# A change to a kernel

A Trainium2 kernel in raw Bass. Each change is traced through the code before it is run; then its result is given, and at the end why.

## The inputs

From the reference program:

~~~python
kernel_name = 'mk_cond_resid_d1_seqx_r4_2e2794'
_drawn_inputs = setup_inputs
def setup_inputs(seed: int=0):
    np.random.seed(seed)
    _w = jnp.asarray
    def _rec_inputs():
        import jax
        import jax.numpy as jnp
        _rk = jax.random.key(seed)
        x = 8.748e-05 + 1 * jax.random.normal(jax.random.fold_in(_rk, 1), (16, 256, 512), jnp.float32)
        _lenS = 256 - jax.random.randint(jax.random.fold_in(_rk, 7), (16,), 0, max(1, 256 // 4) + 1, jnp.int32)
        _lenS2 = 256 - jax.random.randint(jax.random.fold_in(_rk, 8), (16,), 0, max(1, 256 // 4) + 1, jnp.int32)
        cond_2048 = -9.80646e-05 + 1.00041 * jax.random.normal(jax.random.fold_in(_rk, 11), (16, 512), jnp.float32)
        return (x, cond_2048)
    x, cond_2048 = _rec_inputs()
    def _L0_cond_setup():
        import jax, jax.numpy as jnp
        import numpy as np
        DT = 0.01
        EPSILON = 0.08
        ALPHA = 0.7
        BETA = 0.8
        CLAMP = 20.0
        B, T, N = (64, 128, 512)
        def _derivative(q, p, drive, coupling, bias):
            i_couple = jnp.tanh(q) @ coupling.T
            dq = q - q ** 3 / 3.0 - p + drive + i_couple + bias
            dp = EPSILON * (q + ALPHA - BETA * p)
            return (dq, dp)
        def _rk4_step(q, p, drive, coupling, bias):
            dq1, dp1 = _derivative(q, p, drive, coupling, bias)
            dq2, dp2 = _derivative(q + 0.5 * DT * dq1, p + 0.5 * DT * dp1, drive, coupling, bias)
            dq3, dp3 = _derivative(q + 0.5 * DT * dq2, p + 0.5 * DT * dp2, drive, coupling, bias)
            dq4, dp4 = _derivative(q + DT * dq3, p + DT * dp3, drive, coupling, bias)
            q_next = q + DT / 6.0 * (dq1 + 2 * dq2 + 2 * dq3 + dq4)
            p_next = p + DT / 6.0 * (dp1 + 2 * dp2 + 2 * dp3 + dp4)
            q_next = jnp.clip(q_next, -CLAMP, CLAMP)
            p_next = jnp.clip(p_next, -CLAMP, CLAMP)
            return (q_next, p_next)
        key = jax.random.key(seed)
        k1, k2, k3, k4 = jax.random.split(key, 4)
        return {'q0': jax.random.normal(k1, (B, N), dtype=jnp.float32), 'p0': jax.random.normal(k2, (B, N), dtype=jnp.float32), 'input_drive_seq': jax.random.normal(k3, (B, T, N), dtype=jnp.float32), 'coupling': jax.random.normal(k4, (N, N), dtype=jnp.float32) * 0.01, 'bias': jnp.zeros((N,), dtype=jnp.float32)}
    _L0_cond_all = _L0_cond_setup()
    _L0_cond_in = {k: v for k, v in _L0_cond_all.items() if k in ('coupling', 'bias')}
    del _L0_cond_all
    return {'x': x, 'cond_2048': cond_2048, 'L0_cond_coupling': _L0_cond_in['coupling'], 'L0_cond_bias': _L0_cond_in['bias']}
def setup_inputs(seed=0):
    import zlib
    import numpy as np
    out = dict(_drawn_inputs(seed))
    spreads = {'L0_cond_bias': (0.0, 0.1)}
    factors = {}
    for name, (base, spread) in spreads.items():
        noise = np.random.default_rng([zlib.crc32(name.encode()), seed]).standard_normal(out[name].shape)
        drawn = base * np.exp(spread * noise) if base else spread * noise
        out[name] = jnp.asarray(drawn.astype(out[name].dtype))
    for name, factor in factors.items():
        out[name] = (out[name] * factor).astype(out[name].dtype)
    return out
~~~

## The kernel

This version passes the check below.

~~~python
import concourse.bass as bass
from concourse import mybir
from contextlib import ExitStack
fp32 = mybir.dt.float32
fp16 = mybir.dt.float16
u32 = mybir.dt.uint32
ALU = mybir.AluOpType
ACT = mybir.ActivationFunctionType
AX = mybir.AxisListType
DT, EPSILON, ALPHA, BETA, CLAMP = 0.01, 0.08, 0.7, 0.8, 20.0
LO = 2048.0
H3 = [0.5 * DT, DT, DT / 6]
H_OF = [0, 0, 1, 2]
G_TIMES = [H3[m] / H3[0] for m in H_OF]
ONE_THIRD, TWO_THIRDS = 11184810 / 2.0 ** 25, 11184811 / 2.0 ** 24
def build(nc, x, cond, coupling, bias, out):
    B, T, N = x.shape
    P = 128
    J = N // P
    F = J * B
    K = 4
    CH = 8
    NCH = T // CH
    ROWS = B * CH
    SG = K * CH
    JJ = P // ROWS
    YJ = J // JJ
    x_chunks = x.rearrange("b (c t) n -> c b t n", t=CH)
    out_chunks = out.rearrange("b (c t) (h jj n) -> c jj b t h n", t=CH, jj=JJ, n=P)
    ctx = ExitStack()
    with ctx:
        def sb(name, shape, dt=fp32):
            return ctx.enter_context(nc.sbuf_tensor(name, shape, dt))
        def bank(name):
            return ctx.enter_context(nc.psum_tensor(name, [P, 512], fp32))
        def sem(name):
            return ctx.enter_context(nc.semaphore(name))
        ident = sb("ident", [P, P])
        c_nat = sb("c_nat", [P, J, N])
        w_scaled = sb("w_scaled", [P, N])
        w_rest = sb("w_rest", [P, N])
        w_hi = sb("w_hi", [P, J, N], fp16)
        w_lo = sb("w_lo", [P, J, N], fp16)
        c_top = sb("c_top", [P, 4])
        inv_s = sb("inv_s", [P, 1])
        s_up = sb("s_up", [P, 1])
        scales = sb("scales", [P, 4])
        bounds = sb("bounds", [P, 2])
        cond_nat = sb("cond_nat", [B, N])
        bias_nat = sb("bias_nat", [J, P])
        bias3 = sb("bias3", [P, 3, F])
        x_nat = sb("x_nat", [ROWS, N])
        x_t = sb("x_t", [P, CH, F])
        x3 = sb("x3", [P, 3, F])
        drive3 = sb("drive3", [P, 3, F])
        y_t = sb("y_t", [P, F * CH])
        y_nat = sb("y_nat", [P, YJ, P])
        q_in = sb("q_in", [P, K, F])
        q0 = sb("q0", [P, F])
        p_in = sb("p_in", [P, K, F])
        p_new = sb("p_new", [P, F])
        t_hilo = sb("t_hilo", [P, J, 2, B], fp16)
        t_full = sb("t_full", [P, F])
        spare = sb("spare", [P, 16])
        t_lo_top = sb("t_lo_top", [P, 2])
        q_sq = sb("q_sq", [P, F])
        cubic = sb("cubic", [P, F])
        q_drive = sb("q_drive", [P, 2, F])
        base = sb("base", [P, K, F])
        pre = sb("pre", [P, K, F])
        part = sb("part", [P, F])
        leak = sb("leak", [P, K, F])
        alpha3 = sb("alpha3", [P, 3, F])
        p_off = sb("p_off", [P, 2, F])
        base_last = sb("base_last", [P, F])
        slope0 = sb("slope0", [P, F])
        dq = sb("dq", [P, F])
        dq_third = sb("dq_third", [P, F])
        q_middle = sb("q_middle", [P, F])
        q_last = sb("q_last", [P, F])
        thirds = sb("thirds", [P, F])
        pool_spare = sb("pool_spare", [P, CH])
        leak_twice = sb("leak_twice", [P, 2, F])
        leak_sum = sb("leak_sum", [P, 4, F])
        q_true = sb("q_true", [P, F])
        g_banks = [bank(f"g_ps{i}") for i in range(4)]
        g_ps = [[g_banks[2 * odd + h][:, 0:F].rearrange("p (j part b) -> p j part b", j=J // 2, part=2)
                 for h in range(2)] for odd in range(2)]
        wt_ps = g_banks[0:2]
        x_ps = bank("x_ps")[:, 0:F * CH]
        y_ps = bank("y_ps")[:, 0:YJ * P].rearrange("p (h n) -> p h n", n=P)
        setup_ps = bank("setup_ps")[:, 0:F + J]
        ident_zeroed, ident_ready = sem("ident_zeroed"), sem("ident_ready")
        coupling_in, cond_in, bias_in = sem("coupling_in"), sem("cond_in"), sem("bias_in")
        top_of_rows, top_of_all, setup_chain = sem("top_of_rows"), sem("top_of_all"), sem("setup_chain")
        weights_turned, weights_taken = sem("weights_turned"), sem("weights_taken")
        setup_turned, bias_ready, scales_ready = sem("setup_turned"), sem("bias_ready"), sem("scales_ready")
        x_in, x_turned = sem("x_in"), sem("x_turned")
        y_turned, y_out_ready, y_stored = sem("y_turned"), sem("y_out_ready"), sem("y_stored")
        x_next, drive_ready, q_clipped, p_clipped = sem("x_next"), sem("drive_ready"), sem("q_clipped"), sem("p_clipped")
        p_off_ready, q_drive_ready, q_unscaled = sem("p_off_ready"), sem("q_drive_ready"), sem("q_unscaled")
        y_done, sum_chain, q_middle_ready, leaks_summed = (sem("y_done"), sem("sum_chain"), sem("q_middle_ready"),
                                                         sem("leaks_summed"))
        q_last_ready = sem("q_last_ready")
        base_ready, p1_ready, slope_ready, p_summed = sem("base_ready"), sem("p1_ready"), sem("slope_ready"), sem("p_summed")
        leak_ready, sq_ready, cubic_ready, pre_ready = (sem("leak_ready"), sem("sq_ready"), sem("cubic_ready"),
                                                        sem("pre_ready"))
        q_ready, th_hi, th_full, th_lo = ([sem(f"{name}{h}") for h in range(2)]
                                          for name in ("q_ready", "th_hi", "th_full", "th_lo"))
        coupled, part_ready = ([sem(f"{name}{h}") for h in range(2)] for name in ("coupled", "part_ready"))
        HJ, HF = J // 2, F // 2
        def half(t, h):
            return t[:, h * HF:(h + 1) * HF].rearrange("p (j b) -> p j b", j=HJ)
        def over_chunks(eng, body):
            body(0, True, False)
            with eng.Fori(1, NCH - 1) as i:
                body(i, False, False)
            body(NCH - 1, False, True)
        block = ctx.enter_context(nc.Block())
        @block.sync
        def _(sp):
            sp.dma_start(c_nat[:, :, :], coupling.rearrange("(j p) m -> p j m", p=P)).then_inc(coupling_in, 16)
            sp.dma_start(cond_nat[:, :], cond).then_inc(cond_in, 16)
            sp.dma_start(bias_nat[:, :], bias.rearrange("(j p) -> j p", p=P)).then_inc(bias_in, 16)
            sp.dma_start(x_nat[:, :], x_chunks[0]).then_inc(x_in, 16)
            def chunk(i, first, last):
                if not last:
                    sp.wait_ge(x_turned, i + 1)
                if not first:
                    store(i - 1)
                    sp.wait_ge(y_stored, 16 * JJ * i)
                if not last:
                    sp.dma_start(x_nat[:, :], x_chunks[i + 1]).then_inc(x_in, 16)
            def store(c):
                sp.wait_ge(y_out_ready, c + 1)
                for jj in range(JJ):
                    sp.dma_start(out_chunks[c, jj], y_nat[jj * ROWS:(jj + 1) * ROWS, :, :]).then_inc(y_stored, 16)
            over_chunks(sp, chunk)
            store(NCH - 1)
            sp.wait_ge(y_stored, 16 * JJ * NCH)
        @block.tensor
        def _(pe):
            pe.wait_ge(ident_ready, 1)
            pe.wait_ge(cond_in, 16)
            for j in range(J):
                pe.transpose(setup_ps[:, j * B:(j + 1) * B], cond_nat[:, j * P:(j + 1) * P], ident[0:B, 0:B])
            pe.wait_ge(bias_in, 16)
            pe.transpose(setup_ps[:, F:F + J], bias_nat[:, :], ident[0:J, 0:J]).then_inc(setup_turned, 1)
            pe.wait_ge(coupling_in, 16)
            for k in range(J):
                if k >= 2:
                    pe.wait_ge(weights_taken, k - 1)
                for j in range(J):
                    last = pe.transpose(wt_ps[k % 2][:, j * P:(j + 1) * P], c_nat[:, j, k * P:(k + 1) * P], ident[:, :])
                last.then_inc(weights_turned, 1)
            def turn_x(c):
                for j in range(J):
                    last = pe.transpose(x_ps[:, j * ROWS:(j + 1) * ROWS], x_nat[:, j * P:(j + 1) * P],
                                        ident[0:ROWS, 0:ROWS])
                last.then_inc(x_turned, 1)
            def turn_y(c):
                pe.wait_ge(y_done, CH * (c + 1))
                for h in range(YJ):
                    last = pe.transpose(y_ps[:, h, :], y_t[:, h * P:(h + 1) * P], ident[:, :])
                last.then_inc(y_turned, 1)
            pe.wait_ge(x_in, 16)
            turn_x(0)
            pe.wait_ge(weights_taken, J)
            def block_products(odd, j, k, w, out_cols, t_cols, start=False, stop=False):
                return pe.matmul(g_ps[odd][j // HJ][:, j % HJ, out_cols, :], w[:, k, j * P:(j + 1) * P], t_hilo[:, k, t_cols, :],
                                 start=start, stop=stop, skip_group_check=True)
            def couple(n, odd, x_load=None):
                for h in range(2):
                    pe.wait_ge(th_hi[h], n + 1)
                    for j in range(J):
                        for k in range(h * HJ, (h + 1) * HJ):
                            block_products(odd, j, k, w_lo, 1, 0, start=(j % HJ == 0 and k == 0))
                for h in range(2):
                    pe.wait_ge(th_lo[h], n + 1)
                    for jh in range(2):
                        if jh == 1 and h == 0 and x_load is not None:
                            pe.wait_ge(x_in, 16 * (x_load + 1))
                        for j in range(jh * HJ, (jh + 1) * HJ):
                            for k in range(h * HJ, (h + 1) * HJ):
                                last = block_products(odd, j, k, w_hi, slice(0, 2), slice(0, 2), stop=(k == J - 1))
                        if h == 1:
                            last.then_inc(coupled[jh], 1)
            def chunk(i, first, last):
                for s in range(CH):
                    for k in range(K):
                        if s == CH - 1 and k == 1 and not last:
                            couple(SG * i + K * s + k, k % 2, x_load=i + 1)
                        else:
                            couple(SG * i + K * s + k, k % 2)
                        if s == 0 and k == 2 and not first:
                            turn_y(i - 1)
                        if s == CH - 1 and k == 1 and not last:
                            turn_x(i + 1)
            over_chunks(pe, chunk)
            turn_y(NCH - 1)
        @block.scalar
        def _(act):
            act.preload_act_table(ACT.Tanh)
            act.wait_ge(scales_ready, 1)
            scale_regs = []
            for m in range(4):
                reg = act.alloc_register(f"scale{m}")
                act.reg_load(reg, scales[0:1, m:m + 1].bitcast(u32))
                scale_regs.append(reg)
            one_over_s, s_h = scale_regs[0], scale_regs[1:]
            def take_x(step, s):
                src = x_ps[:, s:F * CH:CH]
                act.copy(x_t[:, s, :], src)
                for m in range(3):
                    last = act.activation(x3[:, m, :], src, ACT.Copy, scale=s_h[m])
                last.then_inc(x_next, 1)
            act.wait_ge(x_turned, 1)
            take_x(0, 0)
            def tanh_parts(n, k, step):
                for h in range(2):
                    act.wait_ge(q_ready[h], n + 1)
                    act.activation(t_hilo[:, h * HJ:(h + 1) * HJ, 0, :], half(q_in[:, k, :], h), ACT.Tanh,
                                   scale=one_over_s).then_inc(th_hi[h], 1)
                    act.activation(t_full[:, h * HF:(h + 1) * HF], q_in[:, k, h * HF:(h + 1) * HF], ACT.Tanh,
                                   scale=one_over_s).then_inc(th_full[h], 1)
                if k == 0:
                    act.wait_ge(q_clipped, step + 1)
                act.activation(q_sq[:, :], q0[:, :] if k == 0 else q_in[:, k, :], ACT.Square,
                               scale=one_over_s).then_inc(sq_ready, 1)
                if k == 0:
                    act.activation(q_true[:, :], q0[:, :], ACT.Copy, scale=one_over_s).then_inc(q_unscaled, 1)
            def chunk(i, first, last):
                for s in range(CH):
                    for k in range(K):
                        step = CH * i + s
                        tanh_parts(SG * i + K * s + k, k, step)
                        if k == 2 and not (last and s == CH - 1):
                            act.wait_ge(drive_ready, step + 1)
                            if s == CH - 1:
                                act.wait_ge(x_turned, i + 2)
                            take_x(step + 1, (s + 1) % CH)
                        if s == 0 and k == 3 and not first:
                            take_y(i - 1)
            def take_y(c):
                act.wait_ge(y_turned, c + 1)
                act.copy(y_nat[:, :, :], y_ps[:, :, :]).then_inc(y_out_ready, 1)
            over_chunks(act, chunk)
            act.wait_ge(y_stored, 16 * JJ * (NCH - 1))
            act.wait_ge(q_clipped, T + 1)
            act.activation(q_true[:, :], q0[:, :], ACT.Copy, scale=one_over_s).then_inc(q_unscaled, 1)
            take_y(NCH - 1)
        LINKS = 7
        @block.gpsimd
        def _(pool):
            nc.gpsimd.memset(ident[:, :], 0.0).then_inc(ident_zeroed, 1)
            pool.wait_ge(ident_zeroed, 1)
            nc.gpsimd.affine_select(out=ident[:, :], in_=ident[:, :], compare_op=ALU.not_equal, fill=1.0, base=0,
                                    pattern=[[-1, P]], channel_multiplier=1).then_inc(ident_ready, 1)
            pool.wait_ge(top_of_rows, 1)
            nc.gpsimd.partition_all_reduce(c_top[:, 3:4], c_top[:, 2:3], P, bass.bass_isa.ReduceOp.max).then_inc(top_of_all, 1)
            pool.wait_ge(bias_ready, 1)
            def add_bias(step):
                pool.wait_ge(x_next, step + 1)
                pool.tensor_tensor(drive3[:, :, :], x3[:, :, :], bias3[:, :, :], ALU.add).then_inc(drive_ready, 1)
            add_bias(0)
            def finish_step(step, s):
                pool.wait_ge(q_unscaled, step + 2)
                pool.tensor_tensor(y_t[:, s:F * CH:CH], q_true[:, :], x_t[:, s, :], ALU.add).then_inc(y_done, 1)
            def chunk(i, first, last):
                for s in range(CH):
                    step = CH * i + s
                    n = SG * i + K * s
                    links = [0]
                    def link(ins):
                        links[0] += 1
                        ins.then_inc(sum_chain, 1)
                        return LINKS * step + links[0]
                    def add(dst, a, b):
                        return pool.tensor_tensor(dst, a, b, ALU.add)
                    def less(dst, a, b):
                        return pool.tensor_tensor(dst, a, b, ALU.subtract)
                    pool.wait_ge(p_clipped, step + 1)
                    add(p_off[:, :, :], p_in[:, 0, :].unsqueeze(1).broadcast_to([P, 2, F]),
                        alpha3[:, 0:2, :]).then_inc(p_off_ready, 1)
                    pool.wait_ge(q_clipped, step + 1)
                    pool.wait_ge(drive_ready, step + 1)
                    add(q_drive[:, :, :], drive3[:, 0:2, :],
                        q0[:, :].unsqueeze(1).broadcast_to([P, 2, F])).then_inc(q_drive_ready, 1)
                    pool.wait_ge(leak_ready, n + 1)
                    link(add(leak_sum[:, 0, :], leak[:, 0, :], alpha3[:, 2, :]))
                    if not (first and s == 0):
                        finish_step(step - 1, (s - 1) % CH)
                    pool.wait_ge(q_ready[1], n + 2)
                    moved = link(less(dq[:, :], q_in[:, 1, :], q0[:, :]))
                    pool.wait_ge(sum_chain, moved)
                    third = link(pool.tensor_tensor(dq_third[:, :], dq[:, :], thirds[:, :], ALU.mult))
                    pool.wait_ge(sum_chain, third)
                    add(q_middle[:, :], dq_third[:, :], drive3[:, 2, :]).then_inc(q_middle_ready, 1)
                    pool.wait_ge(leak_ready, n + 2)
                    twice = link(add(leak_twice[:, 0, :], leak[:, 1, :], leak[:, 1, :]))
                    pool.wait_ge(sum_chain, twice)
                    link(add(leak_sum[:, 1, :], leak_twice[:, 0, :], leak_sum[:, 0, :]))
                    pool.wait_ge(leak_ready, n + 3)
                    twice = link(add(leak_twice[:, 1, :], leak[:, 2, :], leak[:, 2, :]))
                    pool.wait_ge(sum_chain, twice)
                    twice = link(add(leak_sum[:, 2, :], leak_twice[:, 1, :], leak_sum[:, 1, :]))
                    pool.wait_ge(sum_chain, twice)
                    if not (last and s == CH - 1):
                        add_bias(step + 1)
                    pool.wait_ge(leak_ready, n + 4)
                    add(leak_sum[:, 3, :], leak[:, 3, :], leak_sum[:, 2, :]).then_inc(leaks_summed, 1)
                    if not (last and s == CH - 1):
                        pool.wait_ge(p_summed, step + 1)
                        add(pool_spare[:, s:s + 1], bounds[:, 0:1], bounds[:, 1:2])
                        pool.tensor_scalar(p_in[:, 0, :], p_new[:, :], bounds[:, 0:1], bounds[:, 1:2], ALU.min,
                                           ALU.max).then_inc(p_clipped, 1)
                    assert links[0] == LINKS
            over_chunks(pool, chunk)
            finish_step(T - 1, CH - 1)
        @block.vector
        def _(dve):
            links = [0]
            def link(ins):
                links[0] += 1
                ins.then_inc(setup_chain, 1)
                dve.wait_ge(setup_chain, links[0])
            dve.wait_ge(coupling_in, 16)
            link(dve.tensor_reduce(c_top[:, 0:1], c_nat[:, :, :], AX.XY, ALU.max))
            link(dve.tensor_reduce(c_top[:, 1:2], c_nat[:, :, :], AX.XY, ALU.min))
            dve.scalar_tensor_tensor(c_top[:, 2:3], c_top[:, 1:2], -1.0, c_top[:, 0:1], ALU.mult,
                                     ALU.max).then_inc(top_of_rows, 1)
            dve.wait_ge(top_of_all, 1)
            link(dve.tensor_scalar(inv_s[:, :], c_top[:, 3:4], H3[0], 2.0 ** -60, ALU.mult, ALU.max))
            link(dve.tensor_scalar(s_up[:, :].bitcast(u32), inv_s[:, :].bitcast(u32), 0x7F800000, None, ALU.bitwise_and))
            link(dve.tensor_scalar(inv_s[:, :], s_up[:, :], 2.0 ** -14, None, ALU.mult))
            link(dve.reciprocal(s_up[:, :], inv_s[:, :]))
            for m in range(3):
                link(dve.tensor_scalar(scales[:, 1 + m:2 + m], s_up[:, :], H3[m], None, ALU.mult))
            link(dve.tensor_scalar(bounds[:, 0:1], s_up[:, :], CLAMP, None, ALU.mult))
            link(dve.tensor_scalar(bounds[:, 1:2], s_up[:, :], -CLAMP, None, ALU.mult))
            dve.tensor_copy(scales[:, 0:1], inv_s[:, :]).then_inc(scales_ready, 1)
            dve.wait_ge(setup_turned, 1)
            for m in range(3):
                bias_cols = setup_ps[:, F:F + J].unsqueeze(2).broadcast_to([P, J, B])
                link(dve.tensor_scalar(bias3[:, m, :].rearrange("p (j b) -> p j b", j=J), bias_cols, scales[:, 1 + m:2 + m], None,
                                       ALU.mult))
            for m, a in enumerate((H3[0] * EPSILON * ALPHA, H3[1] * EPSILON * ALPHA, 6 * ALPHA)):
                link(dve.memset(part[:, :], a))
                link(dve.tensor_scalar(alpha3[:, m, :], part[:, :], s_up[:, 0:1], None, ALU.mult))
            link(dve.memset(thirds[:, :], 1.0 / 3.0))
            dve.tensor_scalar(p_in[:, 0, :], setup_ps[:, 0:F], s_up[:, 0:1], None, ALU.mult).then_inc(p_clipped, 1)
            dve.tensor_scalar(q_in[:, 0, :], setup_ps[:, 0:F], s_up[:, 0:1], None, ALU.mult).then_inc(bias_ready, 1)
            for k in range(J):
                dve.wait_ge(weights_turned, k + 1)
                link(dve.tensor_scalar(w_scaled[:, :], wt_ps[k % 2][:, :], H3[0], s_up[:, 0:1], ALU.mult, ALU.mult))
                link(dve.tensor_copy(w_hi[:, k, :], w_scaled[:, :]))
                link(dve.scalar_tensor_tensor(w_rest[:, :], w_hi[:, k, :], -1.0, w_scaled[:, :], ALU.mult, ALU.add))
                dve.tensor_scalar(w_lo[:, k, :], w_rest[:, :], LO, None, ALU.mult).then_inc(weights_taken, 1)
                dve.wait_ge(weights_taken, k + 1)
            for h in range(2):
                dve.sem_inc(q_ready[h], 1)
            SPARES = 16
            spares = [0]
            def clip_q(n):
                dve.wait_ge(q_ready[1], n + 1)
                dve.tensor_scalar(q0[:, :], q_in[:, 0, :], bounds[:, 0:1], bounds[:, 1:2], ALU.min,
                                  ALU.max).then_inc(q_clipped, 1)
            def split_tanh(n, h):
                carry(th_full[h], n)
                dve.tensor_tensor_reduce(t_hilo[:, h * HJ:(h + 1) * HJ, 1, :], half(t_full, h),
                                         t_hilo[:, h * HJ:(h + 1) * HJ, 0, :], LO, 0.0, ALU.subtract, ALU.max,
                                         t_lo_top[:, h:h + 1]).then_inc(th_lo[h], 1)
            def take_leak(k, q):
                dve.scalar_tensor_tensor(leak[:, k, :], p_in[:, k, :], -BETA, q, ALU.mult,
                                         ALU.add).then_inc(leak_ready, 1)
            def next_p(k):
                ins = dve.scalar_tensor_tensor(p_in[:, k + 1, :], leak[:, k, :], H3[H_OF[k]] * EPSILON,
                                               p_off[:, H_OF[k], :], ALU.mult, ALU.add)
                if k == 0:
                    ins.then_inc(p1_ready, 1)
            def less_p(k):
                on = q_last[:, :] if k == 3 else q_drive[:, H_OF[k], :]
                ins = dve.scalar_tensor_tensor(base[:, k, :], p_in[:, k, :], -H3[H_OF[k]], on, ALU.mult, ALU.add)
                if k == K - 1:
                    ins.then_inc(base_ready, 1)
            def carry(semaphore, n):
                dve.wait_ge(semaphore, n + 1)
                spares[0] = (spares[0] + 1) % SPARES
                dve.memset(spare[:, spares[0]:spares[0] + 1], 0.0)
            def take_cubic(n, q):
                dve.wait_ge(sq_ready, n + 1)
                dve.scalar_tensor_tensor(cubic[:, :], q_sq[:, :], -3.0, q, ALU.add, ALU.mult).then_inc(cubic_ready, 1)
            def take_pre(k, base_k):
                dve.scalar_tensor_tensor(pre[:, k, :], cubic[:, :], -H3[H_OF[k]] / 3.0, base_k, ALU.mult,
                                         ALU.add).then_inc(pre_ready, 1)
            def ahead(n, k, step):
                if k == 0:
                    clip_q(n)
                    carry(drive_ready, step)
                    dve.wait_ge(p_clipped, step + 1)
                    dve.scalar_tensor_tensor(slope0[:, :], p_in[:, 0, :], -H3[0], drive3[:, 0, :], ALU.mult,
                                             ALU.add).then_inc(slope_ready, 1)
                    split_tanh(n, 0)
                    dve.wait_ge(slope_ready, step + 1)
                    dve.tensor_tensor(base[:, 0, :], slope0[:, :], q0[:, :], ALU.add)
                    split_tanh(n, 1)
                    take_cubic(n, q0[:, :])
                    dve.wait_ge(p_off_ready, step + 1)
                    take_leak(k, q0[:, :])
                    dve.wait_ge(cubic_ready, n + 1)
                    take_pre(k, base[:, k, :])
                elif k == 1:
                    carry(q_drive_ready, step)
                    dve.wait_ge(leak_ready, n)
                    next_p(0)
                    dve.wait_ge(p1_ready, step + 1)
                    less_p(k)
                    split_tanh(n, 0)
                    split_tanh(n, 1)
                    take_cubic(n, q_in[:, k, :])
                    dve.wait_ge(q_ready[1], n + 1)
                    take_leak(k, q_in[:, k, :])
                    dve.wait_ge(cubic_ready, n + 1)
                    take_pre(k, base[:, k, :])
                    dve.wait_ge(leak_ready, n + 1)
                    next_p(k)
                elif k == 2:
                    less_p(k)
                    dve.wait_ge(q_ready[1], n + 1)
                    take_leak(k, q_in[:, k, :])
                    split_tanh(n, 0)
                    split_tanh(n, 1)
                    take_cubic(n, q_in[:, k, :])
                    dve.wait_ge(leak_ready, n + 1)
                    next_p(k)
                    dve.wait_ge(cubic_ready, n + 1)
                    take_pre(k, base[:, k, :])
                else:
                    dve.wait_ge(q_middle_ready, step + 1)
                    dve.scalar_tensor_tensor(q_last[:, :], q_in[:, 2, :], TWO_THIRDS, q_middle[:, :], ALU.mult,
                                             ALU.add).then_inc(q_last_ready, 1)
                    dve.wait_ge(q_ready[1], n + 1)
                    take_leak(k, q_in[:, k, :])
                    dve.wait_ge(q_last_ready, step + 1)
                    less_p(k)
                    split_tanh(n, 0)
                    dve.wait_ge(base_ready, step + 1)
                    dve.scalar_tensor_tensor(base_last[:, :], q_in[:, 3, :], ONE_THIRD, base[:, 3, :], ALU.mult,
                                             ALU.add)
                    split_tanh(n, 1)
                    take_cubic(n, q_in[:, k, :])
                    dve.wait_ge(leaks_summed, step + 1)
                    dve.scalar_tensor_tensor(p_new[:, :], leak_sum[:, 3, :], DT * EPSILON / 6.0, p_in[:, 0, :],
                                             ALU.mult, ALU.add).then_inc(p_summed, 1)
                    dve.wait_ge(cubic_ready, n + 1)
                    take_pre(k, base_last[:, :])
            def close(n, k):
                for h in range(2):
                    if h == 0:
                        carry(pre_ready, n)
                    dve.wait_ge(coupled[h], n + 1)
                    dve.scalar_tensor_tensor(half(part, h), g_ps[k % 2][h][:, :, 1, :], G_TIMES[k] / LO,
                                             half(pre[:, k, :], h), ALU.mult, ALU.add).then_inc(part_ready[h], 1)
                for h in range(2):
                    dve.wait_ge(part_ready[h], n + 1)
                    dve.scalar_tensor_tensor(half(q_in[:, (k + 1) % K, :], h), g_ps[k % 2][h][:, :, 0, :], G_TIMES[k],
                                             half(part, h), ALU.mult, ALU.add).then_inc(q_ready[h], 1)
            ahead(0, 0, 0)
            def chunk(i, first, last):
                for s in range(CH):
                    for k in range(K):
                        n = SG * i + K * s + k
                        step = CH * i + s
                        close(n, k)
                        if k < K - 1:
                            ahead(n + 1, k + 1, step)
                        elif not (last and s == CH - 1):
                            ahead(n + 1, 0, step + 1)
            over_chunks(dve, chunk)
            clip_q(K * T)
_INS = ["x", "cond_2048", "L0_cond_coupling", "L0_cond_bias"]
def kernel(**inputs):
    import numpy as _np
    import concourse.bacc as _bacc
    from concourse import mybir as _mybir
    from concourse.bass_utils import run_bass_kernel_spmd as _run
    nc = _bacc.Bacc("TRN2", target_bir_lowering=False, num_devices=1)
    arrays, args = {}, []
    for name in _INS:
        a = _np.ascontiguousarray(inputs[name])
        arrays[f"in_{name}"] = a
        args.append(nc.dram_tensor(f"in_{name}", a.shape, _mybir.dt.from_np(a.dtype), kind="ExternalInput").ap())
    shape = tuple(inputs["x"].shape)
    args.append(nc.dram_tensor("out_0", shape, _mybir.dt.float32, kind="ExternalOutput").ap())
    build(nc, *args)
    r = _run(nc, [arrays], core_ids=[0])
    return r.results[0]["out_0"]
~~~

## The check

Each version is built for the chip and then run in the instruction-level simulator with its race detector on. The run must end, and the outputs must be finite and agree with the reference within bounds. A version can fail by a data race, a semaphore race, a deadlock, NaN or inf, wrong values, a read of memory that it has not written, or a refusal by the build. The simulator fills memory that was never written with NaN and refuses most reads of bytes that still belong to an earlier tile.

## Change 1, to the kernel above

~~~diff
--- before.py
+++ after.py
@@ -81,7 +81,10 @@
         thirds = sb("thirds", [P, F])
         pool_spare = sb("pool_spare", [P, CH])
         leak_twice = sb("leak_twice", [P, 2, F])
-        leak_sum = sb("leak_sum", [P, 4, F])
+        leak_sum = sb("leak_sum", [P, 3, F])
+        p_gain = sb("p_gain", [P, F])
+        p_moved = sb("p_moved", [P, F])
+        p_most = sb("p_most", [P, F])
         q_true = sb("q_true", [P, F])
         g_banks = [bank(f"g_ps{i}") for i in range(4)]
         g_ps = [[g_banks[2 * odd + h][:, 0:F].rearrange("p (j part b) -> p j part b", j=J // 2, part=2)
@@ -99,8 +102,8 @@
         y_turned, y_out_ready, y_stored = sem("y_turned"), sem("y_out_ready"), sem("y_stored")
         x_next, drive_ready, q_clipped, p_clipped = sem("x_next"), sem("drive_ready"), sem("q_clipped"), sem("p_clipped")
         p_off_ready, q_drive_ready, q_unscaled = sem("p_off_ready"), sem("q_drive_ready"), sem("q_unscaled")
-        y_done, sum_chain, q_middle_ready, leaks_summed = (sem("y_done"), sem("sum_chain"), sem("q_middle_ready"),
-                                                         sem("leaks_summed"))
+        y_done, sum_chain, q_middle_ready, p_most_ready = (sem("y_done"), sem("sum_chain"), sem("q_middle_ready"),
+                                                         sem("p_most_ready"))
         q_last_ready = sem("q_last_ready")
         base_ready, p1_ready, slope_ready, p_summed = sem("base_ready"), sem("p1_ready"), sem("slope_ready"), sem("p_summed")
         leak_ready, sq_ready, cubic_ready, pre_ready = (sem("leak_ready"), sem("sq_ready"), sem("cubic_ready"),
@@ -249,7 +252,7 @@
             act.wait_ge(q_clipped, T + 1)
             act.activation(q_true[:, :], q0[:, :], ACT.Copy, scale=one_over_s).then_inc(q_unscaled, 1)
             take_y(NCH - 1)
-        LINKS = 7
+        LINKS = 8
         @block.gpsimd
         def _(pool):
             nc.gpsimd.memset(ident[:, :], 0.0).then_inc(ident_zeroed, 1)
@@ -305,11 +308,11 @@
                     pool.wait_ge(sum_chain, twice)
                     twice = link(add(leak_sum[:, 2, :], leak_twice[:, 1, :], leak_sum[:, 1, :]))
                     pool.wait_ge(sum_chain, twice)
+                    scaled = link(pool.tensor_tensor(p_moved[:, :], leak_sum[:, 2, :], p_gain[:, :], ALU.mult))
+                    pool.wait_ge(sum_chain, scaled)
+                    add(p_most[:, :], p_moved[:, :], p_in[:, 0, :]).then_inc(p_most_ready, 1)
                     if not (last and s == CH - 1):
                         add_bias(step + 1)
-                    pool.wait_ge(leak_ready, n + 4)
-                    add(leak_sum[:, 3, :], leak[:, 3, :], leak_sum[:, 2, :]).then_inc(leaks_summed, 1)
-                    if not (last and s == CH - 1):
                         pool.wait_ge(p_summed, step + 1)
                         add(pool_spare[:, s:s + 1], bounds[:, 0:1], bounds[:, 1:2])
                         pool.tensor_scalar(p_in[:, 0, :], p_new[:, :], bounds[:, 0:1], bounds[:, 1:2], ALU.min,
@@ -348,6 +351,7 @@
                 link(dve.memset(part[:, :], a))
                 link(dve.tensor_scalar(alpha3[:, m, :], part[:, :], s_up[:, 0:1], None, ALU.mult))
             link(dve.memset(thirds[:, :], 1.0 / 3.0))
+            link(dve.memset(p_gain[:, :], DT * EPSILON / 6.0))
             dve.tensor_scalar(p_in[:, 0, :], setup_ps[:, 0:F], s_up[:, 0:1], None, ALU.mult).then_inc(p_clipped, 1)
             dve.tensor_scalar(q_in[:, 0, :], setup_ps[:, 0:F], s_up[:, 0:1], None, ALU.mult).then_inc(bias_ready, 1)
             for k in range(J):
@@ -395,11 +399,11 @@
                                          ALU.add).then_inc(pre_ready, 1)
             def ahead(n, k, step):
                 if k == 0:
-                    clip_q(n)
                     carry(drive_ready, step)
                     dve.wait_ge(p_clipped, step + 1)
                     dve.scalar_tensor_tensor(slope0[:, :], p_in[:, 0, :], -H3[0], drive3[:, 0, :], ALU.mult,
                                              ALU.add).then_inc(slope_ready, 1)
+                    clip_q(n)
                     split_tanh(n, 0)
                     dve.wait_ge(slope_ready, step + 1)
                     dve.tensor_tensor(base[:, 0, :], slope0[:, :], q0[:, :], ALU.add)
@@ -428,6 +432,9 @@
                     less_p(k)
                     dve.wait_ge(q_ready[1], n + 1)
                     take_leak(k, q_in[:, k, :])
+                    dve.wait_ge(q_middle_ready, step + 1)
+                    dve.scalar_tensor_tensor(q_last[:, :], q_in[:, 2, :], TWO_THIRDS, q_middle[:, :], ALU.mult,
+                                             ALU.add).then_inc(q_last_ready, 1)
                     split_tanh(n, 0)
                     split_tanh(n, 1)
                     take_cubic(n, q_in[:, k, :])
@@ -436,22 +443,20 @@
                     dve.wait_ge(cubic_ready, n + 1)
                     take_pre(k, base[:, k, :])
                 else:
-                    dve.wait_ge(q_middle_ready, step + 1)
-                    dve.scalar_tensor_tensor(q_last[:, :], q_in[:, 2, :], TWO_THIRDS, q_middle[:, :], ALU.mult,
-                                             ALU.add).then_inc(q_last_ready, 1)
+                    dve.wait_ge(q_last_ready, step + 1)
+                    less_p(k)
                     dve.wait_ge(q_ready[1], n + 1)
                     take_leak(k, q_in[:, k, :])
-                    dve.wait_ge(q_last_ready, step + 1)
-                    less_p(k)
-                    split_tanh(n, 0)
                     dve.wait_ge(base_ready, step + 1)
                     dve.scalar_tensor_tensor(base_last[:, :], q_in[:, 3, :], ONE_THIRD, base[:, 3, :], ALU.mult,
                                              ALU.add)
+                    carry(p_most_ready, step)
+                    split_tanh(n, 0)
+                    dve.wait_ge(leak_ready, n + 1)
+                    dve.scalar_tensor_tensor(p_new[:, :], leak[:, 3, :], DT * EPSILON / 6.0, p_most[:, :],
+                                             ALU.mult, ALU.add).then_inc(p_summed, 1)
                     split_tanh(n, 1)
                     take_cubic(n, q_in[:, k, :])
-                    dve.wait_ge(leaks_summed, step + 1)
-                    dve.scalar_tensor_tensor(p_new[:, :], leak_sum[:, 3, :], DT * EPSILON / 6.0, p_in[:, 0, :],
-                                             ALU.mult, ALU.add).then_inc(p_summed, 1)
                     dve.wait_ge(cubic_ready, n + 1)
                     take_pre(k, base_last[:, :])
             def close(n, k):
~~~

### Trace

1. The diff in order.
- `leak_sum` shrinks to 3 slots; `p_gain`, `p_moved`, `p_most` ([P, F]) are added.
- Semaphore `leaks_summed` becomes `p_most_ready`.
- `LINKS` 7 becomes 8.
- Pool: `p_moved = leak_sum[2] * p_gain`, then `p_most = p_moved + p_in[0]`. The `leak_ready, n + 4` wait and `leak_sum[3]` go, and two `if` blocks merge.
- Setup: memset of `p_gain`.
- `ahead` k=0: `clip_q(n)` moves from first to after `slope0`.
- k=2: the `q_last` computation arrives, with its `q_middle_ready` wait.
- k=3: `less_p`, `take_leak` and `base_last` are reordered; `carry(p_most_ready, step)` is added; `p_new` now uses `leak[3]` and `p_most`.

2. Shapes and values. B=16, J=4, F=64. Pool links per step: `leak_sum[0]`, `moved`, `third`, twice, `leak_sum[1]`, twice, `leak_sum[2]`, scaled, which is 8 and matches `LINKS`. Slot 3 of `leak_sum` has no remaining user. `p_new` = leak3·c + (leak_sum2·c + p), equal to the old formula up to rounding. New operands are fp32 in SBUF, legal on Pool and Vector. Three extra buffers add 3·256 bytes per partition, less 256.

3. Who writes `p_gain` before Pool reads it? The memset goes through `link`, whose wait precedes the op that increments `bias_ready`. Pool does `pool.wait_ge(bias_ready, 1)` before its chunks. Closed.

4. Could `p_most` be overwritten early? Step 0: Pool writes it and `p_most_ready` becomes 1. DVE's `carry(p_most_ready, 0)` waits for 1, then `p_new` increments `p_summed` to 1. Pool waits for `p_summed` 1 before step 1. Its read of `p_in[0]` precedes `p_most_ready`, hence `p_summed`, hence its own clip into `p_in[0]`. A middle step is the same with step+1. At step 255 nothing overwrites it. Closed by `pool.wait_ge(p_summed, step + 1)`.

5. Does losing `pool.wait_ge(leak_ready, n + 4)` free a read? `leak[3]` is now read by DVE only, after `dve.wait_ge(leak_ready, n + 1)` with n=3, i.e. 4, the count including `take_leak(3)`. Other Pool buffers (`p_off`, `q_drive`, `leak_sum`) are rewritten after `p_summed`, which follows `next_p(2)` and `less_p(2)` on DVE. No loss there.

6. Deadlock? At k=2 DVE waits `q_middle_ready` 1. Pool needs `q_ready[1]` ≥ 2, given by `close(0, 0)`, and at later steps `q_unscaled` ≥ step+1, which ACT gives at k=0 of this step after `q_clipped`. At k=3 `p_most_ready` needs `leak_ready` ≥ 3, given at k=2, and nothing from k=3. `add_bias(step + 1)` needs `x_next`, issued by ACT during k=2 once `drive_ready` is step+1. No cycle appears.

7. k=3 reads. `less_p(3)` reads `q_last` after `q_last_ready` step+1, and `p_in[3]` from `next_p(2)`, which the `part_ready` waits in `close` cover because they are signalled by later DVE ops. `base_last` waits `base_ready`. `take_pre` reads `base_last` after `cubic_ready`, signalled later. All ordered by a semaphore.

8. `spare` columns: carries per step rise from 14 to 15, so a loop body uses 120, and 120 mod 16 = 8. At the back edge the column reused was last written about eight carries earlier, with many self-waits between. Closed.

9. The moved `clip_q`. For n=0 the new DVE order is:
   - `carry(drive_ready, 0)`, wait `p_clipped` 1;
   - `slope0`, incrementing `slope_ready` to 1;
   - `clip_q(0)`: writes `q0`, increments `q_clipped` to 1;
   - `split_tanh(0, 0)`: wait `th_full[0]` 1, memset of `spare`, then the tensor-tensor op;
   - `dve.wait_ge(slope_ready, 1)`;
   - `dve.tensor_tensor(base[:, 0, :], slope0[:, :], q0[:, :], ALU.add)`.
   Before the change `clip_q` stood ahead of `slope0`, so the completion reported by `slope_ready` also covered the write of `q0`. Now that increment belongs to an op issued before `clip_q`.

10. Does another wait order the `q0` write before the `base[0]` read? `th_full[0]` comes from ACT after `q_ready[0]` alone; ACT's `act.wait_ge(q_clipped, step + 1)` stands after both halves. `p_clipped` and `drive_ready` are waited before `clip_q`. DVE never waits on `q_clipped`. The answer is no, for n=0, for a middle step such as n=400 (step 100, `slope_ready` 101), and for n=1020.

11. Do the two ops between them save it? The Trainium skill's VectorE page says the DRAIN does not make a same-engine read-after-write safe. It also says one intervening DVE op removed the stale read in measurement, so silicon would probably return right values here. The check uses a race detector, however, and that measured spacing is not a semaphore. Every other DVE read-after-write traced in this code has a completion wait, such as `p1_ready`, `slope_ready`, `base_ready`, `q_last_ready`, `cubic_ready`, `part_ready`. The q0-to-`base[0]` pair has none.

12. Other readers of `q0`: `take_cubic` waits `sq_ready`, which ACT signals after `q_clipped`, so it and `take_leak(0)` are ordered. Pool waits `q_clipped`. Rewriting `q0` now comes after `p_clipped`, later than before, so Pool's reads are finished. Only `base[0]` is exposed.

13. Weighing. The Pool rearrangement and the k=2 and k=3 moves hold. The `q0` write and its read in `base[0]` are two accesses on VectorE that no semaphore orders, on every schedule and first at step 0. The forecast is a data race on `q0`; the residual chance of passing is that the detector accepts two intervening instructions as order.

Verdict before the run: it fails with a data race (chance of passing: 17 in 100).

### Result

The version failed with a data race.

~~~text
RaceCondition: Single-core race (core 0)
READ(q0) without proper synchronization with prior op WRITE(q0) which is DVE instruction #45, but this READ is only synchronized with DVE instructions through #44.
Prior Instruction I-5697 : DVE TensorScalarPtr wait:S[q_ready1]>=1 out=[dt.float32@q0_set:[[64, 128], [1, 64]]] in=[dt.float32@q_in_set:[[256, 128], [1, 64]], dt.float32@bounds_set:[[2, 128], [1, 1]], dt.float32@bounds_set+1:[[2, 128], [1, 1]]] op0=AluOpType.min reverse0=False op1=AluOpType.max reverse1=False apply_transpose=False is_tensor_scalar_addr=False is_scalar_tensor_tensor=False is_tensor_tensor_scan=False negate_second_output=False  update:S[q_clipped]++1
Current Instruction I-5702 : DVE TensorTensor wait:S[slope_ready]>=1 out=[dt.float32@base_set:[[256, 128], [1, 64]]] in=[dt.float32@slope0_set:[[64, 128], [1, 64]], dt.float32@q0_set:[[64, 128], [1, 64]]] op=AluOpType.add 
~~~

## Trying a fix

Steps 9 to 11 already found this fault: `clip_q` is the write of `q0` by DVE instruction #45, `slope_ready` accounts only through #44, and I-5702 is the `base[:, 0, :]` add. A `q_clipped` wait at `step + 1` keeps the moved order and supplies the missing completion.

~~~diff
--- before.py
+++ after.py
@@ -407,4 +407,5 @@
                     split_tanh(n, 0)
                     dve.wait_ge(slope_ready, step + 1)
+                    dve.wait_ge(q_clipped, step + 1)
                     dve.tensor_tensor(base[:, 0, :], slope0[:, :], q0[:, :], ALU.add)
                     split_tanh(n, 1)
~~~

`clip_q` gives `q_clipped` one increment per step, so `step + 1` is reached exactly by the write that the add reads, at every step. The increment comes from an earlier DVE instruction that needs nothing later, so no deadlock arises. No buffer or count changes. The remaining risk is a second race in the moved k=2 and k=3 lines or the Pool sums, which steps 4 to 8 trace as ordered. Chance of passing: 88 in 100.

The patched version passed the check.

The run confirms that the added `q_clipped` wait orders the `q0` write before its read, and no second fault appears; the patched version was not run on a chip. The patch cures the fault and keeps the moved `clip_q`. The kept `slope_ready` wait is now redundant, since `slope0` is issued before `clip_q`.

## Why change 1 failed

The rule is the race detector's: a VectorE read of what VectorE wrote needs an explicit drain between them, or a wait on an increment that comes from the write, from a compute instruction issued after it on that engine, or from an instruction of another engine that is itself ordered after the write by such a wait, as `sq_ready` is for `take_cubic`. In the original, `clip_q` preceded `slope0`, so one wait on `slope_ready` covered both inputs of the add.

On a chip harm is unlikely. The Trainium skill's VectorE page says the DRAIN does not make a same-engine read-after-write safe, but measured that one intervening VectorE op removed the stale read. Here the `spare` memset and the `t_hilo` op intervene. This kernel on a chip: not run.

The trace in hindsight. Steps 9 and 10 decided it, and the message bears them out.

The recounts in steps 2 and 8 hold: 8 links per step, 15 carries per step against 14, 120 per loop body and 120 mod 16 = 8.

The result settles the doubt left in step 13: the detector does not take two intervening instructions as order. Step 11's view that silicon would probably be right rests on the skill page's measurement and stays not run. The patched version keeps the Pool rearrangement and the k=2 and k=3 moves and passed, which agrees with steps 3 to 8.

To carry over. When an instruction moves past one whose semaphore a later reader waits on, check for each input of that reader that an explicit drain stands between a compute write and the read on one engine, or that the awaited increment comes from the writer, from a compute instruction or an explicit drain issued after a compute writer on its engine, or from another engine's instruction that waits, directly or through others, for such an increment. An intervening VectorE instruction does not satisfy this race detector.
